# A change to a kernel

A Trainium2 kernel in raw Bass for eight cores. Each change is traced through the code before it is run; then its result is given, and at the end why.

## The inputs

From the reference program:

~~~python
kernel_name = 'mk_recurrent_d1_jaxref_1024_bf49bd'
def setup_inputs(seed: int = 0):
    np.random.seed(seed)
    _w = jnp.asarray
    def _L0_attn_setup():
        import jax, jax.numpy as jnp
        import numpy as np
        EPS = float(np.finfo(np.float32).eps)
        SEQ_LEN = 2048
        NUM_HEADS = 16
        DIM_EMB = 1024
        DIM_HEAD = DIM_EMB // NUM_HEADS
        DIM_K = DIM_EMB
        BATCH = 2
        def cosine_positional_encoding(seq_len, dim):
            idx = jnp.arange(seq_len, dtype=jnp.float32)
            scale = 1.0 / (10000.0 ** (jnp.arange(0, dim, 2, dtype=jnp.float32) / dim) + EPS)
            ang = idx[:, None] * scale[None, :]
            return jnp.stack([jnp.sin(ang), jnp.cos(ang)], axis=-1).reshape(seq_len, dim)
        key = jax.random.key(seed)
        ks = jax.random.split(key, 5)
        s = DIM_EMB ** (-0.5)
        return {'x': jax.random.normal(ks[0], (BATCH, SEQ_LEN, DIM_EMB), dtype=jnp.float32), 'Wq': jax.random.normal(ks[1], (DIM_EMB, DIM_EMB), dtype=jnp.float32) * s, 'Wk': jax.random.normal(ks[2], (DIM_EMB, DIM_EMB), dtype=jnp.float32) * s, 'Wv': jax.random.normal(ks[3], (DIM_EMB, DIM_EMB), dtype=jnp.float32) * s, 'Wo': jax.random.normal(ks[4], (DIM_EMB, DIM_EMB), dtype=jnp.float32) * s}
    _L0_attn_in = _L0_attn_setup()
    def _L0_ffn_setup():
        import jax, jax.numpy as jnp
        import numpy as np
        DIM = 1024
        HIDDEN = 3072
        SCALE = 1.0 / 127.0
        def _dequant(w_int, dtype):
            return w_int.astype(dtype) * jnp.asarray(SCALE, dtype)
        key = jax.random.key(seed)
        k_x, k_g, k_u, k_d = jax.random.split(key, 4)
        x = jax.random.normal(k_x, (4, 2048, DIM), dtype=jnp.float32)
        w_gate = jax.random.randint(k_g, (HIDDEN, DIM), -127, 128, dtype=jnp.int32)
        w_up = jax.random.randint(k_u, (HIDDEN, DIM), -127, 128, dtype=jnp.int32)
        w_down = jax.random.randint(k_d, (DIM, HIDDEN), -127, 128, dtype=jnp.int32)
        return {'x': x, 'w_gate': w_gate, 'w_up': w_up, 'w_down': w_down}
    _L0_ffn_in = _L0_ffn_setup()
    _d = {
        "L0_attn_x": _L0_attn_in["x"],
        "L0_attn_Wq": _L0_attn_in["Wq"],
        "L0_attn_Wk": _L0_attn_in["Wk"],
        "L0_attn_Wv": _L0_attn_in["Wv"],
        "L0_attn_Wo": _L0_attn_in["Wo"],
        "L0_ffn_w_gate": _L0_ffn_in["w_gate"],
        "L0_ffn_w_up": _L0_ffn_in["w_up"],
        "L0_ffn_w_down": _L0_ffn_in["w_down"],
    }
    _x0 = _d["L0_attn_x"]
    _d["L0_attn_x"] = jax.random.normal(jax.random.fold_in(jax.random.key(seed), 1), (4, 4096, 1024), dtype=_x0.dtype)
    del _x0
    return _d
~~~

## The kernel

This version passes the check below. Parts that the changes do not touch are left out, as marked.

~~~python
import math
import numpy as np
import ml_dtypes
from contextlib import ExitStack
import concourse.bass as bass
import concourse.mybir as mybir
from concourse.bass_utils import run_bass_kernel_spmd
F32 = mybir.dt.float32
BF16 = mybir.dt.bfloat16
I32 = mybir.dt.int32
AF = mybir.ActivationFunctionType
ALU = mybir.AluOpType
AX = mybir.AxisListType
NB, S, E, NP, HID = 4, 4096, 1024, 8, 3072
EC = E // 128
HC = HID // 128
OWN = S // 2
NT = S // 128
OT = OWN // 128
NJ = 4
SM = 1.0 / math.sqrt(E)
SCLAMP = 1280.0
CG = 0.25 / 127.0 ** 3
NCORES = 2 * NB
def core_rows(t):
    tiles = np.arange(NT)
    rows = (tiles[:, None] * 128 + np.arange(128)[None, :])
    return rows[t::2].reshape(-1), rows[1 - t::2].reshape(-1)
def pos_table():
    EPS = float(np.finfo(np.float32).eps)
    idx = np.arange(S, dtype=np.float64)
    scale = 1.0 / (10000.0 ** (np.arange(0, 64, 2, dtype=np.float64) / 64.0) + EPS)
    ang = idx[:, None] * scale[None, :]
    return np.stack([np.sin(ang), np.cos(ang)], axis=-1).reshape(S, 64).astype(np.float32)
# ... lines 35 to 37 left out
    def columns(w, n):
        return w.reshape(EC, 128, E // n, n).transpose(2, 1, 0, 3)
    lanes = np.arange(E).reshape(NP, 2, 2, 32).transpose(0, 2, 1, 3).reshape(-1)
    def hidden(w):
        return w.reshape(HC, 128, EC, 128).transpose(0, 3, 2, 1)
# ... lines 43 to 69 left out
def block_steps(j):
    full = [s for m in range(4 * j) for s in (m, OT + m)]
    own, oth = 4 * j, OT + 4 * j
    return [[(s, 0, 512, 0, None)] for s in full] + [
        [(own, 0, 512, 0, 0)],
        [(oth, 0, 512, 0, 1)],
        [(own + 1, 128, 384, 0, 0), (oth + 3, 384, 128, 384, 1)],
        [(oth + 1, 128, 384, 0, 1), (own + 3, 384, 128, 384, 0)],
        [(own + 2, 256, 256, 0, 0), (oth + 2, 256, 256, 256, 1)]]
STEP = [(p, j, i, pieces) for p in range(NP) for j in range(NJ)
        for i, pieces in enumerate(block_steps(j))]
LEN = [len(block_steps(j)) for j in range(NJ)]
PAIR = sum(LEN)
NSTEP = len(STEP)
NBATCH = NSTEP // 2
PB = PAIR // 2
def is_first(k):
    return STEP[k][2] == 0
def is_last(k):
    return STEP[k][2] == LEN[STEP[k][1]] - 1
def block_of(k):
    return NJ * STEP[k][0] + STEP[k][1]
def masks_of(k):
    return [x for x in STEP[k][3] if x[4] is not None]
MASKED_BY = np.cumsum([len(masks_of(k)) for k in range(NSTEP)]).tolist()
SUMS = [[] for _ in range(NBATCH + 2)]
SUMMED_IN = {}
SUM_GROUP, _groups = {}, 0
for _k in range(NSTEP):
    if is_first(_k):
        _ks = list(range(_k, _k + LEN[STEP[_k][1]]))
        for _i in range(0, len(_ks), 2):
# ... lines 102 to 104 left out
            _groups += 1
        SUMMED_IN[_group[-1] // 2 + 2] = block_of(_k)
def parts(unit):
    return 1 if unit[0] in ("n", "b") else EC
def time_of(unit):
    return 0.109 if unit[0] == "v" else 0.216
def pair_units(p):
    kq = [("k", p, g) for g in range(8)] + [("q", p, g) for g in range(NJ)]
    out = []
    for i, u in enumerate(kq):
        out.append(u)
        if i % 4 == 3:
            out.append(("n", p, i // 4))
    return out + [("b", p, 0)]
def base_time(b):
    return 1.16 + 0.216 * len(SUMS[b])
def spread_pair(p, v_units):
# ... lines 122 to 125 left out
    after, open_unit = batches[0], None
    for b in batches:
# ... lines 128 to 132 left out
        while queue or v_units or open_unit:
            if open_unit is None:
                head = queue[0] if queue else None
                small = head is not None and head[0] in ("n", "b")
                if small and (b >= after or last):
                    FILL[b].append((queue.pop(0), 0, 1))
                    todo -= 0.216
                    after = b + 1
                    room -= 0.216
                    if ended and not last:
                        break
                    continue
                behind = head is not None and not small and \
                    1.0 - len(queue) / n_kq <= 1.12 * (1.0 - len(v_units) / max(1, n_v)) + 0.04
                if head is not None and not small and (behind or not v_units):
                    open_unit = [queue.pop(0), 0]
                elif v_units:
                    open_unit = [v_units.pop(0), 0]
                else:
                    break
            u, lo = open_unit
            n = parts(u) - lo if last else min(parts(u) - lo, max(0, round(room / time_of(u))))
            if n == 0:
                break
# ... lines 157 to 160 left out
            if open_unit[1] == parts(u):
                if u[0] in ("k", "q"):
                    after = b + 1
                open_unit, ended = None, True
    assert not queue and not v_units and open_unit is None
def spread_out(units, batches, starts):
    units, open_unit = list(units), None
    todo = sum(parts(u) * time_of(u) for u in units)
    for b in batches:
# ... lines 170 to 172 left out
        while units or open_unit:
# ... lines 174 to 177 left out
            u, lo = open_unit
            n = parts(u) - lo if last else min(parts(u) - lo, max(0, round(room / time_of(u))))
            if n == 0:
                break
# ... lines 182 to 185 left out
            if open_unit[1] == parts(u):
                open_unit = None
    assert not units and open_unit is None
FIRST = []
_v = [("v", 0, c) for c in range(NT)]
# ... lines 191 to 197 left out
FIRST = [(_u, 0, parts(_u)) for _u in FIRST]
FILL = [[] for _ in range(NBATCH)]
for _p in range(NP - 1):
    spread_pair(_p, [("v", _p // 2 + 1, c) for c in range(16 * (_p % 2), 16 * (_p % 2) + 16)]
                if _p < 6 else [])
STRIPS = True
END_B = PB * (NP - 1)
spread_out([("o", q, e) for q in range(3) for e in range(EC)][:3 * EC - 3],
           range(END_B + 9, NBATCH), [END_B + 9, END_B + 15, END_B + 26])
LATE = [(("o", 2, _e), 0, EC) for _e in range(EC - 3, EC)]
END = [(("o", 3, _e), 0, EC) for _e in range(EC)]
UNIT = {}
# ... lines 210 to 212 left out
N_FIRST = len(FIRST)
BANK, BEFORE, _last = [], [], {}
for _n in range(len(UNIT)):
    _bank = _n % 4 if _n < N_FIRST else _n % 2
    BANK.append(_bank)
    BEFORE.append(_last.get(_bank))
    _last[_bank] = _n
def kq_ready(p):
    return 1 + max(UNIT[("k", p, 7)], UNIT[("q", p, NJ - 1)])
def v_ready(p):
    return 1 + UNIT[("v", p // 2, NT - 1)]
GU = ([(0, 0), (1, 0)] + [(0, 1), (1, 1), (2, 0), (2, 1)]
      + [(0, 2), (1, 2), (2, 2), (3, 0), (3, 1), (3, 2)] + [(h, 3) for h in range(4)]
      + [(h, q) for h in range(4, HC) for q in range(4)])
GU_AT = {hq: u for u, hq in enumerate(GU)}
LN_OWN = {0: 1, 2: 2, 6: 3}
LN_AT = {g: 18 + 16 * (g - 4) for g in range(4, 8)}
def stats_after(u):
    return [4 * g + u - a for g, a in LN_AT.items() if 0 <= u - a < 4]
def norm_after(u):
    return [4 * g + u - a - 5 for g, a in LN_AT.items() if 0 <= u - a - 5 < 4]
def turn_after(u):
    return [4 * g + u - a - 6 for g, a in LN_AT.items() if 0 <= u - a - 6 < 4]
def build_program():
    nc = bass.Bass("TRN2", target_bir_lowering=False)
    d = {}
    for name, shape, dt in (
            ("x_own", [OWN, E], F32), ("x_oth", [OWN, E], F32), ("x_t", [E, OWN], F32),
            ("pos", [128, S], F32), ("masks", [128, 256], BF16), ("ident", [128, 128], BF16),
            ("ones", [128, 128], BF16), ("sel", [128, 4], F32), ("wqk", [NP, 128, 2 * E], F32),
            ("wv", [NP // 2, 128, 2 * E], F32), ("wo", [E, E], F32),
            ("wgu", [HC, 128, 2 * E], I32), ("wd", [EC, 128, HID], I32)):
        d[name] = nc.dram_tensor(name, shape, dt, kind="ExternalInput").ap()
    d["out_t"] = nc.dram_tensor("out_t", [E, OWN], F32, kind="ExternalOutput").ap()
    gsp = nc.dram_tensor("g_spill", [E, OWN], F32, kind="Internal").ap()
# ... lines 248 to 250 left out
    BASE = 16512
    XN, H = 0, 65536
    TA, WR, XR, NB_, SMALL = 163840, 172032, 188416, 204800, 208896
    def at(name, offset, shape, dt=BF16):
        return nc.alloc_sbuf_tensor_at(name, [128] + shape, dt, offset=BASE + offset)
    def halves(t, n):
        return t[:].rearrange("p (a b) -> p a b", a=n)
    xn = [halves(at(f"xn{i}", XN + 32768 * i, [EC * OWN]), EC) for i in range(2)]
    h = halves(at("h", H, [HC * OWN]), HC)
    xo = [at(f"xo{n}", H + 32768 + 4096 * n, [E], F32) for n in range(OT)]
    tg = [at(f"tg{i}", TA + 2048 * i, [512], F32) for i in range(2)]
    ag = [at(f"ag{i}", TA + 4096 + 2048 * i, [512], F32) for i in range(2)]
    wgu = [at(f"wgu{i}", WR + 4096 * i, [2 * E]) for i in range(4)]
    wd = [at(f"wd{i}", WR + 6144 * i, [HID]) for i in range(2)]
    xr = [at(f"xr{i}", XR + 4096 * i, [E], F32) for i in range(4)]
    xb_own = [at(f"xbo{i}", H + 16384 + 2048 * i, [E]) for i in range(8)]
    xb_oth = [at(f"xb{i}", NB_ + 2048 * i, [E]) for i in range(2)]
    ao = halves(at("ao", H, [NP * OWN]), NP)
    kk = [at(f"kk{i}", H + 32768 + 8192 * i, [S]) for i in range(2)]
    qq = [at(f"qq{i}", H + 49152 + 4096 * i, [OWN]) for i in range(2)]
    ex = [at(f"ex{i}", H + 57344 + 2048 * i, [1024]) for i in range(8)]
    vv = [halves(at(f"vv{i}", a, [NT * 256]), NT) for i, a in enumerate((H + 73728, TA))]
    un = [at(f"un{i}", WR + 8192 + 2048 * i, [512], F32) for i in range(2)]
    wv = [at(f"wv{i}", a, [2 * E]) for i, a in enumerate((WR + 12288, H + 90112))]
    pos = at("pos", XR, [S])
    den = [at(f"den{i}", XR + 8192 + 2048 * i, [512], F32) for i in range(2)]
    rs = at("rs", XR + 12288, [512], F32)
    sq = [at(f"sq{i}", a, [512]) for i, a in enumerate(
        (XR + 14336, XR + 15360, SMALL + 1376, SMALL + 2400))]
    wqk = at("wqk_s", NB_, [2 * E])
    wo = halves(at("wo_s", XN, [EC * E]), EC)
    os_ = [at(f"os{i}", XN + 16384 + 2048 * i, [512], F32) for i in range(8)]
    gs = [at(f"gs{i}", XN + 32768 + 2048 * i, [512], F32) for i in range(8)]
    xs = [at(f"xs{i}", XN + 49152 + 2048 * i, [512], F32) for i in range(8)]
    ident = at("ident_s", SMALL, [128])
    ones = at("ones_s", SMALL + 256, [128])
    masks = at("masks_s", SMALL + 512, [256])
    bias = at("bias", SMALL + 1024, [NP * NJ], F32)
    powers = at("powers", SMALL + 1152, [4], F32)
    norm = at("norm", SMALL + 1184, [4], F32)
    kall = at("kall", SMALL + 1216, [1], F32)
    spread = at("spread", SMALL + 1248, [12])
    sel = at("sel_s", SMALL + 1280, [4], F32)
    st = [at(f"st{i}", SMALL + 1376 + 64 * i, [12], F32) for i in range(8)]
    mv = [at(f"mv{i}", SMALL + 1888 + 32 * i, [8], F32) for i in range(2)]
    var = [at(f"var{i}", SMALL + 1952 + 32 * i, [4], F32) for i in range(2)]
    rstd = [at(f"rstd{i}", SMALL + 2016 + 32 * i, [4], F32) for i in range(2)]
    def x_tile(n):
        return xo[n] if n < OT else xr[n % 4]
    def xb_tile(n):
        return xb_own[n % 8] if n < OT else xb_oth[n % 2]
    def xn_group(g):
        return xn[g // 4][:, :, (g % 4) * 512:(g % 4 + 1) * 512]
    def xn_tile(n):
        return xn[n // OT][:, :, (n % OT) * 128:(n % OT + 1) * 128]
    with ExitStack() as top:
        e = top.enter_context
        def sem(name):
            return e(nc.semaphore(name))
        def sems(name, n):
            return [sem(f"{name}{i}") for i in range(n)]
        sc = [e(nc.psum_tensor(f"sc{i}", [128, 1024], F32)) for i in range(2)]
        av = e(nc.psum_tensor("av", [128, 512], F32))
        sm = e(nc.psum_tensor("sm", [128, 512], F32))
        pf = [e(nc.psum_tensor(f"pf{i}", [128, 512], F32)) for i in range(2)]
        gate = [sc[0][:, 0:512], sc[1][:, 0:512], av[:]]
        up = [sc[0][:, 512:1024], sc[1][:, 512:1024], sm[:]]
        turned = [pf[i][:].bitcast(BF16) for i in range(2)]
        bank = [pf[0], pf[1], av, sm]
        ident_landed, consts_landed = sem("ident_landed"), sem("consts_landed")
        powers_set = sem("powers_set")
        x_landed, xr_landed = sems("x_landed", OT), sems("xr_landed", 4)
        bn_done, stats_done, var_done, rstd_done = (sem("bn_done"), sem("stats_done"),
                                                    sem("var_done"), sem("rstd_done"))
        xn_done, turn_done, turn_read = sem("xn_done"), sem("turn_done"), sem("turn_read")
        wgu_landed, wd_landed = sems("wgu_landed", 4), sems("wd_landed", 2)
        gate_done, up_done, tanh_done = sem("gate_done"), sem("up_done"), sem("tanh_done")
        silu_done, h_done = sem("silu_done"), sem("h_done")
        down_done, tanh2_done, g_done = sem("down_done"), sem("tanh2_done"), sem("g_done")
        g_spilled = sems("g_spilled", 2)
        pos_landed, wqk_landed, wv_landed = sem("pos_landed"), sem("wqk_landed"), sems("wv_landed", 2)
        wo_landed = sem("wo_landed")
        fill_full, fill_read, sq_done = sem("fill_full"), sem("fill_read"), sem("sq_done")
        spread_done, kall_done, bias_min = sem("spread_done"), sem("kall_done"), sem("bias_min")
        bias_ready = sem("bias_ready")
        sc_done, exp_done, masked, av_done = (sem("sc_done"), sem("exp_done"), sem("masked"),
                                              sem("av_done"))
        sm_done, sm_copied, sm_read = sem("sm_done"), sem("sm_copied"), sem("sm_read")
        av_read, ln_done, rs_done, ao_done = (sem("av_read"), sem("ln_done"), sem("rs_done"),
                                              sem("ao_done"))
        g_landed, xt_landed = sems("g_landed", 8), sems("xt_landed", 8)
        gated, out_ready, out_stored = sem("gated"), sem("out_ready"), sems("out_stored", 8)
        def down_of(v):
            return gate[v % 3]
        def out_unit(i):
            q, ec = i // EC, i % EC
            return slice(ec * 128, (ec + 1) * 128), slice(q * 512, (q + 1) * 512)
        with nc.Block("all") as block:
            @block.sync
            def _(sync):
                sync.dma_start(out=ident[:], in_=d["ident"]).then_inc(ident_landed, 16)
                for n in range(NT):
                    if n >= OT + 4:
                        sync.wait_ge(xn_done, n - 3)
                    landed = x_landed[n] if n < OT else xr_landed[n % 4]
                    sync.dma_start(out=x_tile(n)[:], in_=x_rows[n]).then_inc(landed, 16)
                for v in range(4 * EC):
                    rows, cols = slice(v // 4 * 128, v // 4 * 128 + 128), slice(v % 4 * 512, v % 4 * 512 + 512)
                    sync.wait_ge(g_done, v + 1)
                    sync.dma_start(out=gsp[rows, cols], in_=ag[v % 2][:]).then_inc(g_spilled[v % 2], 16)
                def load(i):
                    rows, cols = out_unit(i)
                    sync.dma_start(out=gs[i % 8][:], in_=gsp[rows, cols]).then_inc(g_landed[i % 8], 16)
                    sync.dma_start(out=xs[i % 8][:], in_=d["x_t"][rows, cols]).then_inc(xt_landed[i % 8], 16)
                for par in range(2):
                    sync.wait_ge(g_spilled[par], 16 * 2 * EC)
                sync.wait_ge(fill_full, kq_ready(NP - 1))
                for i in range(8):
                    load(i)
                for i in range(4 * EC):
                    rows, cols = out_unit(i)
                    sync.wait_ge(out_ready, i + 1)
                    sync.dma_start(out=d["out_t"][rows, cols], in_=os_[i % 8][:]
                                   ).then_inc(out_stored[i % 8], 16)
                    if i + 8 < 4 * EC:
                        load(i + 8)
                for i in range(8):
                    sync.wait_ge(out_stored[i], 16 * EC // 2)
            @block.gpsimd
            def _(gpsimd):
                def hidden_done(hc):
                    gpsimd.wait_ge(up_done, 1 + max(GU_AT[hc, q] for q in range(4)))
                def scale_of(g, tile=None):
                    cols = slice(0, 4) if tile is None else slice(tile, tile + 1)
                    gpsimd.wait_ge(var_done, g + 4 if tile is None else tile + 1)
                    gpsimd.tensor_tensor(rstd[g % 2][:, cols], var[g % 2][:, cols], powers[:, cols], ALU.pow
                                         ).then_inc(rstd_done, 1)
                gpsimd.dma_start(out=wgu[0][:], in_=d["wgu"][0]).then_inc(wgu_landed[0], 16)
                gpsimd.memset(powers[:], -0.5).then_inc(powers_set, 1)
                gpsimd.wait_ge(powers_set, 1)
                for n in range(4):
                    scale_of(0, n)
                for hc in range(1, HC):
                    if hc >= 4:
                        hidden_done(hc - 4)
                    else:
                        gpsimd.wait_ge(x_landed[4 * hc - 1], 16)
                    gpsimd.dma_start(out=wgu[hc % 4][:], in_=d["wgu"][hc]).then_inc(wgu_landed[hc % 4], 16)
                    if hc < 4:
                        scale_of(hc)
                    if hc in (8, 12, 16, 20):
                        scale_of(hc // 4 + 2)
                    if hc == 21:
                        gpsimd.wait_ge(xn_done, NT)
                        gpsimd.dma_start(out=pos[:], in_=d["pos"]).then_inc(pos_landed, 16)
                        gpsimd.wait_ge(turn_done, NT)
                        gpsimd.dma_start(out=wqk[:], in_=d["wqk"][0]).then_inc(wqk_landed, 16)
                for ec in range(EC):
                    if ec < 2:
                        hidden_done(HC - 3 + ec)
                    else:
                        gpsimd.wait_ge(down_done, 4 * (ec - 1))
                    gpsimd.dma_start(out=wd[ec % 2][:], in_=d["wd"][ec]).then_inc(wd_landed[ec % 2], 16)
                    if ec == 1:
                        hidden_done(HC - 1)
                        gpsimd.dma_start(out=wv[0][:], in_=d["wv"][0]).then_inc(wv_landed[0], 16)
                gpsimd.wait_ge(down_done, 4 * EC)
                gpsimd.dma_start(out=wv[1][:], in_=d["wv"][1]).then_inc(wv_landed[1], 16)
                for p in range(1, NP):
                    gpsimd.wait_ge(fill_full, kq_ready(p - 1))
                    gpsimd.dma_start(out=wqk[:], in_=d["wqk"][p]).then_inc(wqk_landed, 16)
                    if p in (1, 3):
                        duo = (p + 3) // 2
                        gpsimd.wait_ge(fill_full, 1 + UNIT["v", duo - 2, NT - 1])
                        gpsimd.dma_start(out=wv[duo % 2][:], in_=d["wv"][duo]).then_inc(wv_landed[duo % 2], 16)
                gpsimd.wait_ge(fill_full, kq_ready(NP - 1))
                gpsimd.dma_start(out=wo, in_=wo_rows).then_inc(wo_landed, 16)
            @block.tensor
            def _(tensor):
                def turn(n):
                    if n == 0:
                        tensor.wait_ge(ident_landed, 16)
                    tensor.wait_ge(xn_done, n + 1)
                    if n >= 2:
                        tensor.wait_ge(turn_read, n - 1)
                    for ec in range(EC):
                        mm = tensor.matmul(turned[n % 2][:, ec * 128:(ec + 1) * 128],
                                           xb_tile(n)[:, ec * 128:(ec + 1) * 128], ident[:],
                                           start=True, stop=True, is_transpose=True)
                    mm.then_inc(turn_done, 1)
                def gate_up(u):
                    hc, q = GU[u]
                    tensor.wait_ge(wgu_landed[hc % 4], 16 * (hc // 4 + 1))
                    tensor.wait_ge(turn_read, 4 * (q + 1))
                    if u >= 3:
                        tensor.wait_ge(h_done, u - 2)
                    for dst, first, done in ((gate[u % 3], 0, gate_done), (up[u % 3], E, up_done)):
                        for ec in range(EC):
                            mm = tensor.matmul(dst, wgu[hc % 4][:, first + ec * 128:first + (ec + 1) * 128],
                                               xn_group(q)[:, ec, :], start=(ec == 0), stop=(ec == EC - 1))
                        mm.then_inc(done, 1)
# ... lines 452 to 461 left out
                for v in range(4 * EC):
                    ec, q = v // 4, v % 4
                    tensor.wait_ge(wd_landed[ec % 2], 16 * (ec // 2 + 1))
                    if v < 3:
                        tensor.wait_ge(h_done, max(GU_AT[HC - 1, q] + 1, len(GU) - 2 + v))
                    else:
                        tensor.wait_ge(h_done, len(GU))
                        tensor.wait_ge(g_done, v - 2)
# ... lines 470 to 474 left out
                def fill(unit, lo, hi, strips):
                    n = UNIT[unit]
                    dst = bank[BANK[n]]
                    lanes = [slice(32 * t, 32 * t + 32) for t in range(4)] if strips else [slice(0, 128)]
                    if lo == 0 and BEFORE[n] is not None:
                        tensor.wait_ge(fill_read, BEFORE[n] + 1)
                    if lo == 0 and n == 2:
                        tensor.wait_ge(g_done, 4 * EC)
                    if unit[0] in ("k", "q"):
                        _, p, g = unit
                        if lo == 0:
                            if n == 0:
                                tensor.wait_ge(turn_read, NT)
                            tensor.wait_ge(wqk_landed, 16 * (p + 1))
                        first = 0 if unit[0] == "k" else E
                        for ec in range(lo, hi):
                            for lane in lanes:
# ... lines 492 to 510 left out
                    elif unit[0] == "b":
                        tensor.wait_ge(spread_done, unit[1] + 1)
                        for lane in lanes:
                            mm = tensor.matmul(dst[lane, 0:12], ones[:, lane], spread[:], start=True, stop=True)
                    else:
                        _, q, ec = unit
                        if lo == 0:
                            tensor.wait_ge(wo_landed, 16)
                            tensor.wait_ge(ao_done, NJ * (NP - 1) + q + 1)
                        for rc in range(lo, hi):
                            for lane in lanes:
                                at0 = ec * 128
                                mm = tensor.matmul(dst[lane, :], wo[:, rc, at0 + lane.start:at0 + lane.stop],
                                                   ao[:, rc, q * 512:(q + 1) * 512],
                                                   start=(rc == 0), stop=(rc == NP - 1))
                    if hi == parts(unit):
                        mm.then_inc(fill_full, 1)
                def scores(k):
                    p, j, i, pieces = STEP[k]
                    if i == 0 and j == 0:
                        tensor.wait_ge(fill_read, kq_ready(p))
                    if k >= 2:
# ... lines 533 to 541 left out
                def values(k):
# ... lines 543 to 551 left out
                    for piece in pieces:
                        slot, q0, w, c0, _ = piece
                        for t in range(4):
                            mm = tensor.matmul(av[32 * t:32 * t + 32, q0:q0 + w],
                                               vv[p // 2 % 2][:, slot, p % 2 * 128 + 32 * t:p % 2 * 128 + 32 * t + 32],
                                               ex[k % 8][:, t % 2 * 512 + c0:t % 2 * 512 + c0 + w],
                                               start=is_first(k), stop=is_last(k) and piece is pieces[-1])
                    mm.then_inc(av_done, 1)
                def sums(ks):
                    if is_first(ks[0]) and block_of(ks[0]) >= 1:
                        tensor.wait_ge(sm_read, block_of(ks[0]))
                    n = max(len(STEP[k][3]) for k in ks)
                    for idx in range(-n, 0):
                        for i, k in enumerate(ks):
# ... lines 566 to 569 left out
                            for hd in range(2):
                                t = 2 * i + hd
                                mm = tensor.matmul(sm[32 * t:32 * t + 32, q0:q0 + w], ones[:, 0:32],
                                                   ex[k % 8][:, hd * 512 + c0:hd * 512 + c0 + w],
                                                   start=is_first(ks[0]),
                                                   stop=idx == -1 and (is_last(k) or is_last(k + 1)))
                    mm.then_inc(sm_done, 1)
                for unit, lo, hi in FIRST:
                    fill(unit, lo, hi, False)
                for b in range(NBATCH):
                    scores(2 * b)
                    scores(2 * b + 1)
                    early = b >= 1 and is_last(2 * b - 2)
                    if early:
                        values(2 * b - 2)
# ... lines 585 to 599 left out
            def _(scalar):
                def turned_out(n):
                    scalar.wait_ge(turn_done, n + 1)
                    scalar.copy(xn_tile(n), turned[n % 2].rearrange("p (ec t) -> p ec t", ec=EC)
                                ).then_inc(turn_read, 1)
                scalar.wait_ge(x_landed[3], 16)
                scalar.dma_start(out=ones[:], in_=d["ones"]).then_inc(consts_landed, 16)
                scalar.dma_start(out=masks[:], in_=d["masks"]).then_inc(consts_landed, 16)
                scalar.dma_start(out=sel[:], in_=d["sel"]).then_inc(consts_landed, 16)
                for n in range(4):
                    turned_out(n)
                for u in range(len(GU)):
                    if u in (2, 6, 12):
                        g = {2: 1, 6: 2, 12: 3}[u]
                        for n in range(4 * g, 4 * g + 4):
                            turned_out(n)
                    scalar.wait_ge(gate_done, u + 1)
                    if u >= 2:
                        scalar.wait_ge(silu_done, u - 1)
                    scalar.activation(tg[u % 2][:], gate[u % 3], AF.Tanh, scale=1.0 / 254.0
                                      ).then_inc(tanh_done, 1)
                    for n in turn_after(u):
                        turned_out(n)
                for v in range(4 * EC):
                    scalar.wait_ge(down_done, v + 1)
                    if v < 2:
                        scalar.wait_ge(silu_done, len(GU))
                    else:
                        scalar.wait_ge(g_done, v - 1)
                    scalar.activation(tg[v % 2][:], down_of(v), AF.Tanh, scale=CG).then_inc(tanh2_done, 1)
                def log_sum(blk):
                    scalar.wait_ge(sm_read, blk + 1)
                    scalar.activation(den[blk % 2][0:64, :], den[blk % 2][0:64, :], AF.Ln).then_inc(ln_done, 1)
                def reciprocal(blk, half):
                    scalar.wait_ge(ln_done, blk + 1)
                    if half == 0 and blk >= 1:
                        scalar.wait_ge(ao_done, blk)
                    scalar.activation(rs[64 * half:64 * half + 64, :], den[blk % 2][0:64, :], AF.Exp,
                                      scale=-1.0).then_inc(rs_done, 1)
                for k in range(NSTEP):
                    p, j, i, _ = STEP[k]
                    if i == 0 and j == 0:
                        scalar.wait_ge(bias_ready, p + 1)
                    scalar.wait_ge(sc_done, k + 1)
                    if k >= 8:
                        scalar.wait_ge(sm_done, SUM_GROUP[k - 8] + 1)
                    scalar.activation(ex[k % 8][:], sc[k % 2][:], AF.Exp, scale=SM,
                                      bias=bias[:, NJ * p + j:NJ * p + j + 1]).then_inc(exp_done, 1)
                    if k % 2 == 1:
                        b = k // 2
                        if b - 1 in SUMMED_IN:
                            log_sum(SUMMED_IN[b - 1])
                        if b - 2 in SUMMED_IN:
                            reciprocal(SUMMED_IN[b - 2], 0)
                        if b - 3 in SUMMED_IN:
                            reciprocal(SUMMED_IN[b - 3], 1)
                log_sum(NP * NJ - 1)
                reciprocal(NP * NJ - 1, 0)
                reciprocal(NP * NJ - 1, 1)
            @block.vector
            def _(vector):
                def stats(n):
                    s, x = st[n % 8], x_tile(n)
                    if n < OT:
                        vector.wait_ge(x_landed[n], 16)
                    else:
                        vector.wait_ge(xr_landed[n % 4], 16 * (n // 4 - OT // 4 + 1))
                    vector.bn_stats(s[:, 0:6], x[:, 0:512])
                    vector.bn_stats(s[:, 6:12], x[:, 512:1024]).then_inc(bn_done, 1)
                    vector.wait_ge(bn_done, n + 1)
                    if n % 4 == 0 and n >= 8:
                        vector.wait_ge(xn_done, n - 4)
                    g, i = n // 4 % 2, n % 4
                    vector.bn_aggr(mv[g][:, 2 * i:2 * i + 2], s[:]).then_inc(stats_done, 1)
                    if n < 4:
                        vector.wait_ge(stats_done, n + 1)
                        vector.tensor_scalar(var[g][:, i:i + 1], mv[g][:, 2 * i + 1:2 * i + 2], 1e-5, None,
                                             ALU.add).then_inc(var_done, 1)
                    elif i == 3:
                        vector.wait_ge(stats_done, n + 1)
                        vector.tensor_scalar(var[g][:], mv[g][:].rearrange("p (i two) -> p i two", two=2)[:, :, 1],
                                             1e-5, None, ALU.add).then_inc(var_done, 1)
                def normalise(n):
                    g, i = n // 4, n % 4
                    vector.wait_ge(rstd_done, n + 1 if g == 0 else g + 4)
                    if 8 <= n < OT:
                        vector.wait_ge(turn_done, n - 7)
                    if n >= OT + 2:
                        vector.wait_ge(turn_done, n - 1)
                    vector.tensor_scalar(xb_tile(n)[:], x_tile(n)[:], mv[g % 2][:, 2 * i:2 * i + 1],
                                         rstd[g % 2][:, i:i + 1], ALU.subtract, ALU.mult
                                         ).then_inc(xn_done, 1)
                def own_group(g):
                    for n in range(4 * g, 4 * g + 4):
                        stats(n)
                    for n in range(4 * g, 4 * g + 4):
                        normalise(n)
# ... lines 697 to 701 left out
                for u in range(len(GU)):
# ... lines 703 to 706 left out
                    vector.scalar_tensor_tensor(ag[u % 2][:], tg[u % 2][:], 1.0, gate[u % 3],
                                                ALU.add, ALU.mult).then_inc(silu_done, 1)
                    vector.wait_ge(up_done, u + 1)
                    vector.wait_ge(silu_done, u + 1)
                    vector.tensor_tensor(h[:, hc, q * 512:(q + 1) * 512], ag[u % 2][:], up[u % 3],
                                         ALU.mult).then_inc(h_done, 1)
                    for n in stats_after(u):
                        stats(n)
                    for n in norm_after(u):
                        normalise(n)
                for v in range(4 * EC):
                    vector.wait_ge(tanh2_done, v + 1)
                    if v >= 2:
                        vector.wait_ge(g_spilled[v % 2], 16 * (v // 2))
                    else:
                        vector.wait_ge(h_done, len(GU))
                    vector.scalar_tensor_tensor(ag[v % 2][:], tg[v % 2][:], 1.0, down_of(v),
                                                ALU.add, ALU.mult).then_inc(g_done, 1)
                def fill(unit):
                    n = UNIT[unit]
                    src = bank[BANK[n]]
                    if unit[0] in ("k", "q"):
                        kind, p, g = unit
                        dst = (kk if kind == "k" else qq)[p % 2][:, g * 512:(g + 1) * 512]
                        if n == 0:
                            vector.wait_ge(pos_landed, 16)
                        if p >= 2 and g == 0:
                            vector.wait_ge(sc_done, PAIR * (p - 1))
                        vector.wait_ge(fill_full, n + 1)
                        vector.tensor_tensor(dst, src[:], pos[:, g * 512:(g + 1) * 512], ALU.add
                                             ).then_inc(fill_read, 1)
                        vector.wait_ge(fill_read, n + 1)
                        if g % 4 == 0 and (kind, p, g) != ("k", 0, 0):
                            before = {"q": ("n", p, 1), "k": ("n", p, 0) if g else ("n", p - 1, 2)}[kind]
                            vector.wait_ge(fill_full, UNIT[before] + 1)
                        vector.tensor_tensor(sq[g % 4][:], dst, dst, ALU.mult).then_inc(sq_done, 1)
                    elif unit[0] == "v":
                        _, duo, c = unit
                        if c == 0 and duo >= 2:
                            vector.wait_ge(av_done, PAIR * 2 * (duo - 1))
                        if c == 0 and duo == 1:
                            for par in range(2):
                                vector.wait_ge(g_spilled[par], 16 * 2 * EC)
                        vector.wait_ge(fill_full, n + 1)
                        vector.tensor_copy(vv[duo % 2][:, c, :], src[:, 0:256]).then_inc(fill_read, 1)
                    elif unit[0] == "n":
# ... lines 753 to 755 left out
                        if i == 2:
                            vector.wait_ge(fill_read, n + 1)
                            for c in range(3):
                                op = vector.tensor_scalar(spread[:, 4 * c:4 * c + 4], sel[:], norm[:, c:c + 1],
                                                          None, ALU.mult)
                            op.then_inc(spread_done, 1)
                    elif unit[0] == "b":
                        p = unit[1]
                        vector.wait_ge(fill_full, n + 1)
                        vector.reduce_max(kall[:], src[:, 0:8], axis=AX.X).then_inc(kall_done, 1)
                        b = bias[:, NJ * p:NJ * (p + 1)]
                        vector.wait_ge(kall_done, p + 1)
                        vector.tensor_scalar(b, src[:, 8:12], kall[:, 0:1], 0.5, ALU.add, ALU.mult
                                             ).then_inc(fill_read, 1)
                        vector.wait_ge(fill_read, n + 1)
                        vector.tensor_scalar(b, b, SCLAMP, -SM, ALU.min, ALU.mult).then_inc(bias_min, 1)
                        vector.wait_ge(bias_min, p + 1)
                        vector.tensor_scalar(b, b, 12.0, None, ALU.add).then_inc(bias_ready, 1)
                    else:
                        _, q, ec = unit
                        i = EC * q + ec
# ... lines 777 to 780 left out
                        vector.scalar_tensor_tensor(os_[i % 8][:], src[:], CG, gs[i % 8][:],
                                                    ALU.mult, ALU.mult).then_inc(fill_read, 1)
                        vector.wait_ge(xt_landed[i % 8], 16 * (i // 8 + 1))
                        vector.wait_ge(fill_read, n + 1)
                        vector.tensor_tensor(os_[i % 8][:], os_[i % 8][:], xs[i % 8][:], ALU.add
                                             ).then_inc(out_ready, 1)
                def mask(k):
                    for _, _, _, c0, m in masks_of(k):
                        part = ex[k % 8][:].rearrange("p (hd c) -> p hd c", hd=2)[:, :, c0:c0 + 128]
                        vector.wait_ge(exp_done, k + 1)
                        vector.tensor_tensor(part, part,
                                             masks[:, m * 128:(m + 1) * 128].unsqueeze(1).broadcast_to([128, 2, 128]),
                                             ALU.mult).then_inc(masked, 1)
                def values_out(k):
                    blk = block_of(k)
                    vector.wait_ge(av_done, k + 1)
                    if blk >= 2:
                        vector.wait_ge(ao_done, blk - 1)
                    vector.tensor_copy(un[blk % 2][:], av[:]).then_inc(av_read, 1)
                def sums_out(k):
                    blk = block_of(k)
                    d = den[blk % 2][0:64, :]
                    vector.wait_ge(sm_done, SUM_GROUP[k] + 1)
                    if blk >= 2:
                        vector.wait_ge(rs_done, 2 * (blk - 1))
                    vector.tensor_copy(d, sm[64:128, :]).then_inc(sm_copied, 1)
                    vector.wait_ge(sm_copied, blk + 1)
                    vector.tensor_tensor(d, sm[0:64, :], d, ALU.add).then_inc(sm_read, 1)
                def block_scaled(blk):
                    p, j = blk // NJ, blk % NJ
                    vector.wait_ge(rs_done, 2 * (blk + 1))
                    vector.wait_ge(av_read, blk + 1)
                    vector.tensor_tensor(ao[:, p, j * 512:(j + 1) * 512], un[blk % 2][:], rs[:], ALU.mult
                                         ).then_inc(ao_done, 1)
                vector.wait_ge(consts_landed, 48)
                for unit, lo, hi in FIRST:
                    fill(unit)
                for b in range(NBATCH):
                    for k in (2 * b - 2, 2 * b - 1):
                        if k >= 0:
                            mask(k)
                    if b >= 1 and is_last(2 * b - 2):
                        values_out(2 * b - 2)
                    for unit, lo, hi in FILL[b]:
                        if hi == parts(unit):
                            fill(unit)
                    if b >= 1 and is_last(2 * b - 1):
                        values_out(2 * b - 1)
                    if b - 4 in SUMMED_IN:
                        block_scaled(SUMMED_IN[b - 4])
                    for ks in SUMS[b]:
                        if is_last(ks[-1]):
# ... lines 833 to 836 left out
                sums_out(NSTEP - 1)
                block_scaled(NP * NJ - 1)
                for unit, lo, hi in LATE + END:
                    fill(unit)
# ... lines 841 to 857 left out
~~~

## The check

Each version is built for the chip and then run in the instruction-level simulator with its race detector on. The run must end, and the outputs must be finite and agree with the reference within bounds. A version can fail by a data race, a semaphore race, a deadlock, NaN or inf, wrong values, a read of memory that it has not written, or a refusal by the build. The simulator fills memory that was never written with NaN and refuses most reads of bytes that still belong to an earlier tile.

## Change 1, to the kernel above

~~~diff
--- before.py
+++ after.py
@@ -274,7 +274,6 @@
     wv = [at(f"wv{i}", a, [2 * E]) for i, a in enumerate((WR + 12288, H + 90112))]
     pos = at("pos", XR, [S])
     den = [at(f"den{i}", XR + 8192 + 2048 * i, [512], F32) for i in range(2)]
-    rs = at("rs", XR + 12288, [512], F32)
     sq = [at(f"sq{i}", a, [512]) for i, a in enumerate(
         (XR + 14336, XR + 15360, SMALL + 1376, SMALL + 2400))]
     wqk = at("wqk_s", NB_, [2 * E])
@@ -287,6 +286,7 @@
     masks = at("masks_s", SMALL + 512, [256])
     bias = at("bias", SMALL + 1024, [NP * NJ], F32)
     powers = at("powers", SMALL + 1152, [4], F32)
+    minus = at("minus", SMALL + 3424, [1], F32)
     norm = at("norm", SMALL + 1184, [4], F32)
     kall = at("kall", SMALL + 1216, [1], F32)
     spread = at("spread", SMALL + 1248, [12])
@@ -387,7 +387,8 @@
                                          ).then_inc(rstd_done, 1)
                 gpsimd.dma_start(out=wgu[0][:], in_=d["wgu"][0]).then_inc(wgu_landed[0], 16)
                 gpsimd.memset(powers[:], -0.5).then_inc(powers_set, 1)
-                gpsimd.wait_ge(powers_set, 1)
+                gpsimd.memset(minus[:], -1.0).then_inc(powers_set, 1)
+                gpsimd.wait_ge(powers_set, 2)
                 for n in range(4):
                     scale_of(0, n)
                 for hc in range(1, HC):
@@ -416,6 +417,11 @@
                         gpsimd.dma_start(out=wv[0][:], in_=d["wv"][0]).then_inc(wv_landed[0], 16)
                 gpsimd.wait_ge(down_done, 4 * EC)
                 gpsimd.dma_start(out=wv[1][:], in_=d["wv"][1]).then_inc(wv_landed[1], 16)
+                def reciprocal(blk):
+                    d = den[blk % 2]
+                    gpsimd.wait_ge(sm_read, blk + 1)
+                    gpsimd.tensor_tensor(d[:], d[:], minus[:, 0:1].broadcast_to([128, 512]), ALU.pow
+                                         ).then_inc(rs_done, 1)
                 for p in range(1, NP):
                     gpsimd.wait_ge(fill_full, kq_ready(p - 1))
                     gpsimd.dma_start(out=wqk[:], in_=d["wqk"][p]).then_inc(wqk_landed, 16)
@@ -423,8 +429,13 @@
                         duo = (p + 3) // 2
                         gpsimd.wait_ge(fill_full, 1 + UNIT["v", duo - 2, NT - 1])
                         gpsimd.dma_start(out=wv[duo % 2][:], in_=d["wv"][duo]).then_inc(wv_landed[duo % 2], 16)
+                    if p >= 2:
+                        reciprocal(NJ * (p - 2) + 3)
+                    for j in range(3):
+                        reciprocal(NJ * (p - 1) + j)
                 gpsimd.wait_ge(fill_full, kq_ready(NP - 1))
                 gpsimd.dma_start(out=wo, in_=wo_rows).then_inc(wo_landed, 16)
+                reciprocal(NJ * (NP - 2) + 3)
             @block.tensor
             def _(tensor):
                 def turn(n):
@@ -628,14 +639,13 @@
                         scalar.wait_ge(g_done, v - 1)
                     scalar.activation(tg[v % 2][:], down_of(v), AF.Tanh, scale=CG).then_inc(tanh2_done, 1)
                 def log_sum(blk):
+                    d = den[blk % 2]
                     scalar.wait_ge(sm_read, blk + 1)
-                    scalar.activation(den[blk % 2][0:64, :], den[blk % 2][0:64, :], AF.Ln).then_inc(ln_done, 1)
-                def reciprocal(blk, half):
-                    scalar.wait_ge(ln_done, blk + 1)
-                    if half == 0 and blk >= 1:
-                        scalar.wait_ge(ao_done, blk)
-                    scalar.activation(rs[64 * half:64 * half + 64, :], den[blk % 2][0:64, :], AF.Exp,
-                                      scale=-1.0).then_inc(rs_done, 1)
+                    scalar.activation(d[:], d[:], AF.Ln).then_inc(ln_done, 1)
+                def reciprocal(blk):
+                    d = den[blk % 2]
+                    scalar.wait_ge(ln_done, blk - NJ * (NP - 1) + 1)
+                    scalar.activation(d[:], d[:], AF.Exp, scale=-1.0).then_inc(rs_done, 1)
                 for k in range(NSTEP):
                     p, j, i, _ = STEP[k]
                     if i == 0 and j == 0:
@@ -647,15 +657,12 @@
                                       bias=bias[:, NJ * p + j:NJ * p + j + 1]).then_inc(exp_done, 1)
                     if k % 2 == 1:
                         b = k // 2
-                        if b - 1 in SUMMED_IN:
+                        if SUMMED_IN.get(b - 1, -1) >= NJ * (NP - 1):
                             log_sum(SUMMED_IN[b - 1])
-                        if b - 2 in SUMMED_IN:
-                            reciprocal(SUMMED_IN[b - 2], 0)
-                        if b - 3 in SUMMED_IN:
-                            reciprocal(SUMMED_IN[b - 3], 1)
+                        if SUMMED_IN.get(b - 2, -1) >= NJ * (NP - 1):
+                            reciprocal(SUMMED_IN[b - 2])
                 log_sum(NP * NJ - 1)
-                reciprocal(NP * NJ - 1, 0)
-                reciprocal(NP * NJ - 1, 1)
+                reciprocal(NP * NJ - 1)
             @block.vector
             def _(vector):
                 def stats(n):
@@ -799,18 +806,19 @@
                     vector.tensor_copy(un[blk % 2][:], av[:]).then_inc(av_read, 1)
                 def sums_out(k):
                     blk = block_of(k)
-                    d = den[blk % 2][0:64, :]
+                    d = den[blk % 2]
                     vector.wait_ge(sm_done, SUM_GROUP[k] + 1)
                     if blk >= 2:
-                        vector.wait_ge(rs_done, 2 * (blk - 1))
-                    vector.tensor_copy(d, sm[64:128, :]).then_inc(sm_copied, 1)
-                    vector.wait_ge(sm_copied, blk + 1)
-                    vector.tensor_tensor(d, sm[0:64, :], d, ALU.add).then_inc(sm_read, 1)
+                        vector.wait_ge(ao_done, blk - 1)
+                    vector.tensor_copy(d[0:64, :], sm[64:128, :]).then_inc(sm_copied, 1)
+                    vector.tensor_copy(d[64:128, :], sm[0:64, :]).then_inc(sm_copied, 1)
+                    vector.wait_ge(sm_copied, 2 * (blk + 1))
+                    vector.tensor_tensor(d[:], sm[:], d[:], ALU.add).then_inc(sm_read, 1)
                 def block_scaled(blk):
                     p, j = blk // NJ, blk % NJ
-                    vector.wait_ge(rs_done, 2 * (blk + 1))
+                    vector.wait_ge(rs_done, blk + 1)
                     vector.wait_ge(av_read, blk + 1)
-                    vector.tensor_tensor(ao[:, p, j * 512:(j + 1) * 512], un[blk % 2][:], rs[:], ALU.mult
+                    vector.tensor_tensor(ao[:, p, j * 512:(j + 1) * 512], un[blk % 2][:], den[blk % 2][:], ALU.mult
                                          ).then_inc(ao_done, 1)
                 vector.wait_ge(consts_landed, 48)
                 for unit, lo, hi in FIRST:
~~~

### Trace

1. The hunks in order.
 - `rs` goes, freeing XR+12288.
 - `minus`, [128,1] F32, appears at SMALL+3424.
 - GpSimd memsets it, and the wait on `powers_set` becomes 2.
 - GpSimd gains `reciprocal(blk)`: wait `sm_read`, in-place pow on `den[blk % 2]`, `rs_done` +1. It is called inside the `p` loop and once after the `wo` load, for blocks 0..27.
 - Scalar's `log_sum` and `reciprocal` now cover all 128 partitions and run only for blocks >= NJ*(NP-1) = 28. `rs_done` is +1 per block.
 - Vector's `sums_out` waits `ao_done` instead of `rs_done`, makes two copies (`sm_copied` +2) and one full-width add.
 - `block_scaled` waits `rs_done` blk+1 and reads `den`.

2. Space and initialisation of `minus`. `sq[3]` is at SMALL+2400 with 512 BF16 = 1024 bytes, so it ends at SMALL+3424, exactly where `minus` starts. The end is 16512+208896+3424+4 = 228836, below 224 KiB = 229376. GpSimd writes it, and `wait_ge(powers_set, 2)` needs both memsets, so every later read on that engine sees it written. Closed.

3. Operand legality. The pow reads two SBUF operands, `d` and a step-0 broadcast of `minus`, and writes SBUF; no PSUM is touched, and ALU.pow through GpSimd `tensor_tensor` is already used in `scale_of`. The add `tensor_tensor(d[:], sm[:], d[:])` has one PSUM input, which the Trainium skill allows on VectorE (two would be wrong). The copies shift 64 partitions, starting at 0 or 64. Closed.

4. Values. `d[0:64]` takes sm[64:128] and `d[64:128]` takes sm[0:64]; adding sm gives the same head sums in both halves. That is what the two `rs` halves held. pow(-1) and exp(-ln) both give the reciprocal. The wait `sm_copied >= 2*(blk+1)` covers both copies of this block. Closed.

5. Block numbers. `block_steps(j)` has 8j+5 entries: LEN = 5, 13, 21, 29, PAIR = 68, PB = 34. With `SUMMED_IN[_group[-1] // 2 + 2]`:
 - block 0 ends at step 4, summed in b=4;
 - block 1 ends at 17, b=10;
 - block 2 ends at 38, b=21;
 - block 3 ends at 67, b=35;
 - block 26 ends at 446, b=225;
 - block 27 ends at 475, b=239;
 - block 28 ends at 480, b=242.
 The filling of SUMS is partly left out, but this key is printed.

6. Can `den` be overwritten early? `sums_out(blk)` waits `ao_done >= blk-1`, meaning block blk-2 has been scaled, and that was the last reader of the same `den` slot. For block 4 (b=38) it needs block 2, scaled at b=25. For block 28 (b=242) it needs `ao_done` 27, meaning block 26, scaled at b=229. All earlier in Vector's own order, so neither a race nor a cycle. Closed.

7. Does GpSimd deadlock by its new order? At p=1 it does blocks 0..2 (last sum b=21), then at p=2 waits `kq_ready(1)`, whose units are filled during pair 0, loads `wqk[2]`, and does block 3, summed at b=35 and scaled at b=39. The load of `wqk[2]` is needed only by the fills of pair 1. The `wv` waits at p=1 and p=3 concern duo 0 (in FIRST) and duo 1 (spread over pairs 0 and 1), both reached without anything later on GpSimd. At p=7 blocks 23..26, then `kq_ready(7)` and the `wo` load, then block 27, summed at b=239. No cycle appears. Closed.

8. Scalar's waits. `ln_done` now counts from block 28, and the wait is blk-28+1: 1 for block 28, 4 for block 31. `log_sum` for 28 runs on Scalar at b=243, `reciprocal(28)` at b=244. The last two calls are for block 31. Consistent.

9. `rs_done` now has two incrementing engines: GpSimd for blocks 0..27, Scalar for 28..31. Question: can `block_scaled(27)`, which waits `rs_done >= 28`, be met by Scalar's increment for block 28 in place of GpSimd's for block 27? Vector runs `block_scaled(27)` when b-4 = 239, so at b=243. It runs `sums_out(28)` at b=242, before that. `sums_out(28)` needs only `ao_done >= 27` and its own `sm_done`, nothing from block 27's reciprocal. After it `sm_read` is 29, so Scalar may do `log_sum(28)` and `reciprocal(28)`; neither waits on GpSimd.

10. Could another chain hold Scalar back until block 27 is done? Scalar at b=244 runs steps 488 and 489, waiting on `sc_done` and on `sm_done` of the groups of steps 480 and 481. The group of 481 opens block 29 and waits `sm_read >= 29`, which b=242 supplies. Masks of block 29 start after its eight full steps, at step 489, handled by Vector at b=245. END_B is 238 and the first `o` units start at b=247, so no fill at 243 or 244 ties them. `values_out(28)` is at Vector b=241. The waits in `scores` and `values` are partly left out, but no printed line makes Scalar wait for `ao_done` 28 or for GpSimd's pow.

11. So with 27 increments already in (block 26's being forced by `ao_done` 27), the 28th may be GpSimd's pow on `den[1]` or Scalar's Exp on `den[0]`. Had Scalar's come first, Vector would read `den[1]` while GpSimd was still writing it. The Trainium skill says engines run in parallel and synchronise only through semaphores, so queue positions on GpSimd and Scalar give no order. On timing GpSimd has about three batches of lead and will usually win, so values would probably be right; the ambiguity of the wait remains.

12. Other block-28-and-later waits: 29 in `block_scaled(28)` comes after `block_scaled(27)` on Vector, and Scalar's later increments are FIFO among themselves. If GpSimd's 28th is late, the same ambiguity extends to them, but the first is 27.

13. Weighing: space, legality, values, `den` reuse and GpSimd ordering close. The remaining fault is the handover of `rs_done` from GpSimd to Scalar at blocks 27 and 28, a wait that increments from two unordered engines can meet. The data race on `den[1]` follows from that same wait. The forecast is a semaphore race on `rs_done`.

Verdict before the run: it fails with a semaphore race (chance of passing: 10 in 100).

### Result

The version failed with a semaphore race.

~~~text
SemaphoreRace: DVE (I-22239) waits for semaphore $167 rs_done >= 28, which can be met by Pool (I-585) (incremented it to 28) and also by Activation (I-19585) (incremented it to 29): on hardware the wait may pass after either.
~~~

## Trying a fix

Step 9 found it: the wait in DVE I-22239 is `block_scaled(27)`, Pool I-585 gives 28 for block 27, and Activation I-19585 gives 29 for block 28. Pool's increment must come first, so Scalar's `reciprocal` has to wait for `rs_done >= blk`.

~~~diff
--- before.py
+++ after.py
@@ -646,4 +646,5 @@
                     d = den[blk % 2]
                     scalar.wait_ge(ln_done, blk - NJ * (NP - 1) + 1)
+                    scalar.wait_ge(rs_done, blk)
                     scalar.activation(d[:], d[:], AF.Exp, scale=-1.0).then_inc(rs_done, 1)
                 for k in range(NSTEP):
~~~

For block 28 Scalar waits for count 28, which only Pool can complete, so its increment to 29 follows the counted ones. For blocks 29 to 31 the wait counts Scalar's own earlier increments. Pool's block 27 needs `sm_read` 28 from b=239 and the `kq_ready(7)` fills, both before Scalar's b=244, so no cycle is seen. Space is unchanged. The remaining risk is a fault in left-out lines that the first one hid. Chance of passing: 88 in 100.

The patched version passed the check.

The pass confirms that with `scalar.wait_ge(rs_done, blk)` the wait at the handover is no longer ambiguous and no second fault shows; the patched version was not run on a chip. The patch cures the fault and keeps the change whole. It gives up an overlap: Scalar's Exp for block 28, and all that Scalar issues after it, now wait for Pool's block 27. For blocks 29 to 31 the added wait asks only for Scalar's own earlier increments.

## Why change 1 failed

The deciding rule: an increment that a wait did not count is safe when it is ordered after that wait, or after the increments that the wait counted. Here it was ordered after neither. In the kernel before the change Scalar alone incremented `rs_done`, in its own order.

A chip could be harmed: the Trainium skill says engines run in parallel and synchronise only through semaphores. If Scalar came first, Vector could read `den[1]` before or during GpSimd's pow. How often that happens was not run.

The trace in hindsight. The forecast was right. Step 9 decided it, with the question whether Scalar's increment for block 28 could stand in for GpSimd's for block 27. Steps 5 and 6 supplied b=239 and 242 for the sums and `ao_done` 27 as the limit; these steps hold.

Step 12 is wrong where it extends the ambiguity to the later waits. `block_scaled(28)` runs at b=246 and waits for 29. Scalar's increment for block 29 needs `sums_out(29)`, which Vector runs at b=248. Before that wait passes, Scalar can therefore have given only one increment, so the count of 29 needs all 28 of GpSimd's. The waits for blocks 29 to 31 come after it on Vector, and from there only Scalar increments. Only the wait of `block_scaled(27)` is ambiguous, because block 28 is so short that its sums are taken at b=242, before that wait at b=243.

Steps 9 and 10 rest partly on left-out lines: the body after `if is_last(ks[-1])`, and waits in `scores` and `values`. Step 7 rests on the partly left-out `spread_pair`. The failing result settles that nothing hidden orders the two increments. The timing lead in step 11 is a guess, not run. The possible `den[1]` race in steps 11 and 13 follows from the same wait. The patched version does not have it, since Scalar's increment for block 28 there comes after GpSimd's for block 27.

To carry over. When a change moves some of the increments of a counting semaphore to a second engine, take the wait at the handover and check whether the new engine's first increment can land before the old engine's last. If that first increment is ordered neither after the wait nor after the increments that the wait counts, the count does not say whose work is done.
